# A change to a kernel

A Trainium2 kernel in raw Bass. Each change is traced through the code before it is run; then its result is given, and at the end why.

## The inputs

From the reference program:

~~~python
kernel_name = 'mk_perceiver_d1_seqx_r4_f0b60f'
~~~

The reference program's inputs, by name, type and shape:

~~~text
x: float32 [64, 32, 256]
ctx_768: float32 [64, 257, 192]
L0_xattn_Wq: float32 [256, 256]
L0_xattn_bq: float32 [256]
L0_xattn_Wk: float32 [192, 256]
L0_xattn_bk: float32 [256]
L0_xattn_Wv: float32 [192, 256]
L0_xattn_bv: float32 [256]
L0_xattn_Wo: float32 [256, 256]
L0_xattn_bo: float32 [256]
L0_attn_Wr: float32 [256, 2]
L0_attn_br: float32 [2]
L0_attn_step_bias: float32 [3]
L0_attn_ln1_g: float32 [256]
L0_attn_ln1_b: float32 [256]
L0_attn_ln2_g: float32 [256]
L0_attn_ln2_b: float32 [256]
L0_attn_ls1: float32 [256]
L0_attn_ls2: float32 [256]
L0_attn_Wqkv: float32 [256, 768]
L0_attn_Wout: float32 [256, 256]
L0_attn_Wgate: float32 [256, 256]
L0_attn_Win_ssm: float32 [256, 512]
L0_attn_conv_w: float32 [256, 1, 4]
L0_attn_conv_b: float32 [256]
L0_attn_Wout_ssm: float32 [256, 256]
L0_attn_Wg: float32 [256, 8]
L0_attn_W1: float32 [8, 256, 512]
L0_attn_W2: float32 [8, 512, 256]
L0_attn_W3: float32 [8, 256, 512]
L0_ffn_Wr: float32 [256, 8]
L0_ffn_br: float32 [8]
L0_ffn_W1: float32 [8, 256, 1024]
L0_ffn_b1: float32 [8, 1024]
L0_ffn_W2: float32 [8, 1024, 256]
L0_ffn_b2: float32 [8, 256]
~~~

## The kernel

This version passes the check below. Parts that the changes do not touch are left out, as marked.

~~~python
from contextlib import ExitStack
import numpy as np
import concourse.bass as bass
from concourse import mybir
F32 = mybir.dt.float32
I32 = mybir.dt.int32
U32 = mybir.dt.uint32
F32R = mybir.dt.float32r
ALU = mybir.AluOpType
ACT = mybir.ActivationFunctionType
AXX = mybir.AxisListType.X
P = 128
B, L, D = 64, 32, 256
S, DC = 257, 192
H, HD = 16, 16
N = B * L
# ... lines 17 to 85 left out
def rest_of_context(pool, o, b, par, slot):
    pool.wait_ge(o["ch_ready"], b * 2 + 2)
    pool.tensor_tensor(o["cs"][:, par, 1, :, 0:S], o["ctx"][:, slot, :, par, :], o["cs"][:, par, 0, :, 0:S],
                       ALU.subtract).then_inc(o["cr_ready"], 1)
def query_phase(nc, io, xs, qs, finite, o, xw, csum, eps, load_early):
    with ExitStack() as st:
        p = Mem(nc, st)
        ident = p.sb("qa_ident", [P, P])
# ... lines 94 to 120 left out
        def _(sp):
            for c in range(4):
                sp.dma_start(xs[:, 4 * c:4 * c + 4, :],
                             io["x"].rearrange("(t p) d -> p t d", p=P)[:, 4 * c:4 * c + 4, :]).then_inc(x_loaded[c], 16)
                if c == 1:
                    sp.dma_start(ident[:], io["c_ident"]).then_inc(w_loaded, 16)
# ... lines 127 to 132 left out
        def _(pool):
# ... lines 134 to 142 left out
            for n, (a, ws) in enumerate(((xw["Wk"], o["wks"]), (xw["Wv"], o["wvs"]))):
                pool.wait_ge(o["wh_ready"], 3 * n + 2)
                pool.tensor_tensor(ws[:, 1, :], a[:, 0, :], ws[:, 0, :], ALU.subtract).then_inc(o["wl_ready"], 1)
                pool.wait_ge(o["wl_ready"], 2 * n + 1)
                pool.tensor_tensor(ws[64:P, 2, :], a[64:P, 1, :], ws[64:P, 2, :], ALU.subtract).then_inc(o["wl_ready"], 1)
# ... lines 148 to 154 left out
        def _(dve):
# ... lines 156 to 166 left out
            def scales(h):
                g = slice(HT * h, HT * h + HT)
                dve.wait_ge(sqrt_ready, h + 1)
                rsqrt_refined(dve, rt[:, g], rs[:, g], tmp[:, g], step, 5 * h, ve[:, g])
            def rest(c):
                for h in range(2):
                    dve.wait_ge(q_stored, 2 * c + h + 1)
                    part = [qs[:, a, h, 512 * c:512 * c + 512] for a in range(2)]
                    dve.scalar_tensor_tensor(out=part[1], in0=qp[:, c % 2, h, :], scalar=bq[:, h:h + 1], in1=part[0],
                                             op0=ALU.add, op1=ALU.subtract,
                                             accum_out=finite[:, 2 * B + 2 * c + h:2 * B + 2 * c + h + 1]
                                             ).then_inc(rest_stored, 1)
            def normalise(c):
                if c >= 2:
                    dve.wait_ge(tp_ready, 2 * c - 2)
                for j in range(4):
                    t = 4 * c + j
                    dve.tensor_scalar(xn[:, c % 2, j, :], xs[:, t, :], mv[:, t, 0:1], rs[:, t:t + 1],
                                      ALU.subtract, ALU.mult).then_inc(xn_ready, 1)
# ... lines 186 to 212 left out
        def _(act):
            def root(h):
                g = slice(T // 2 * h, T // 2 * h + T // 2)
# ... lines 216 to 220 left out
            for c in range(4):
                if c == 1:
                    act.wait_ge(xw.loaded, xw.total)
                    for a, ws in ((xw["Wk"], o["wks"]), (xw["Wv"], o["wvs"])):
                        for k in range(2):
                            act.activation(ws[:, 2 * k, :], a[:, k, :], ACT.Copy).then_inc(o["wh_ready"], 1)
                        act.activation(ws[0:64, 3, :], a[0:64, 1, :], ACT.Copy).then_inc(o["wh_ready"], 1)
                if c == 2:
                    act.wait_ge(o["pad_ready"], 1)
                    act.activation(o["cs"][:, :, :, :, S].rearrange("p a b c -> p (a b c)"), o["pad"][:], ACT.Copy
                                   ).then_inc(o["ch_pad_ready"], 1)
                    act.wait_ge(o["ctx_loaded"][0], 48)
                    for b in range(2):
                        for k in range(2):
                            act.activation(o["cs"][:, b, 0, k, 0:S], o["ctx"][:, 0, k, b, :], ACT.Copy,
# ... lines 236 to 241 left out
        def _(pe):
            pe.wait_ge(w_loaded, 48)
            def turn(c):
# ... lines 245 to 247 left out
                for k in range(2):
                    for j in range(4):
                        mm = pe.transpose(tp[:, c % 2, k, P * j:P * j + P], xn[:, c % 2, j, P * k:P * k + P], ident[:])
# ... lines 251 to 279 left out
def cross_attention_phase(nc, io, w, xs, qs, oT, finite, csum, mean, vlx, o, load_late, retired):
    with ExitStack() as st:
# ... lines 282 to 284 left out
        ident, istack, mask64, maskj = w["c_ident"], w["c_istack"], w["c_mask64"], w["c_maskj"]
# ... lines 286 to 346 left out
        def static(b):
            return isinstance(b, int)
# ... lines 349 to 368 left out
        def _(pe):
            pe.wait_ge(w.loaded, w.total)
            def project_k(b, par):
# ... lines 372 to 374 left out
                for h in range(2):
# ... lines 376 to 380 left out
                    out, c = kvp[:, (par + h) % 2, 0:SE], slice(P * h, P * h + P)
# ... lines 382 to 398 left out
            def scores(b, par):
                pe.wait_ge(q_ready, b * 2 + 2)
                for h in range(2):
# ... lines 402 to 405 left out
                    for n, (a, c) in enumerate(((0, 0), (0, 1), (1, 0))):
                        for j in range(2):
                            rows = slice(64 * j, 64 * j + 64)
# ... lines 409 to 411 left out
            def turn(b, par, h):
                pe.wait_ge(exp_ready, b * 4 + (2 * h + 2))
                pe.wait_ge(pT_ready, b * 2 + h)
                for g in (2 * h, 2 * h + 1):
                    for t in range(2):
                        c = (2 * (g % 2) + t) * P
                        mm = pe.transpose(ptp[:, c:c + P], pr[:, par, g, P * t:P * t + P], ident[:])
# ... lines 419 to 478 left out
        def _(pool):
# ... lines 480 to 484 left out
            def groups(a):
                return a.rearrange("p (g c) -> p g c", g=G)
# ... lines 487 to 490 left out
            def last_value(b, par, vs):
# ... lines 492 to 497 left out
                pool.tensor_tensor(groups(tl[:]), groups(vb[:, vs, :]), spread(plast[:, par, :]),
                                   ALU.mult).then_inc(tl_ready, 1)
            def normalise(b, par):
# ... lines 501 to 507 left out
                pool.tensor_tensor(groups(on[:]), groups(ol[:]), spread(rinv[:, par, :]), ALU.mult).then_inc(on_ready, 1)
# ... lines 509 to 531 left out
        def _(act):
# ... lines 533 to 539 left out
            def high_context(b, par, slot):
                if static(b):
                    act.wait_ge(ctx_loaded[slot], 48 * (b // 4 + 1))
                elif par == 0:
# ... lines 544 to 546 left out
                for k in range(2):
                    act.activation(cs[:, par, 0, k, 0:S], ctx[:, slot, k, par, :], ACT.Copy,
# ... lines 549 to 554 left out
            def store_v(b, par, vs):
# ... lines 556 to 558 left out
                act.activation(v[:, vs, :, :, :, 0:32].rearrange("p t g j c -> p (t g j) c"),
                               kvp[:, par, :].rearrange("p (n c) -> p n c", c=32), ACT.Copy).then_inc(v_ready, 1)
# ... lines 561 to 575 left out
        def _(dve):
            dve.wait_ge(w.loaded, w.total)
            def rest_k(b, par, h):
                dve.wait_ge(kh_ready, b * 2 + h + 1)
                dve.scalar_tensor_tensor(out=kT[:, par, 1, h, :], in0=kvp[:, (par + h) % 2, 0:SE], scalar=bk[:, h:h + 1],
                                         in1=kT[:, par, 0, h, :], op0=ALU.add, op1=ALU.subtract,
# ... lines 582 to 659 left out
def constants():
    p = np.arange(P)
    return {
# ... lines 663 to 668 left out
        "c_route": np.concatenate([
            (p[:, None] < p) - 1.0, np.ones((P, P)), np.tile(p % T != 0, (P, 1)), np.tile(np.arange(E), (P, 1)),
            np.tile(CAP * np.arange(E), (P, 1)), np.tile(CAP * np.arange(1, E + 1), (P, 1)),
# ... lines 672 to 700 left out
def merge_phase(nc, w, rc, oT, finite, mean, xs, xin, nT, idle, base, base_written, base_added, load_early):
    with ExitStack() as st:
        p = Mem(nc, st)
        wo, g1, b1, ident, ones = w["Wo"], w["g1"], w["b1"], rc["ident"], rc["ones"]
# ... lines 705 to 761 left out
        def _(pe):
# ... lines 763 to 773 left out
            def turn(i):
# ... lines 775 to 778 left out
                for k in range(2):
                    for j in range(GT):
                        mm = pe.transpose(tp[:, i % 2, k, P * j:P * j + P], xh[:, GT * i + j, P * k:P * k + P], ident[:])
# ... lines 782 to 789 left out
        def _(dve):
# ... lines 791 to 812 left out
            def scales(h):
                dve.wait_ge(step, link.n)
                g = slice(HT * h, HT * h + HT)
# ... lines 816 to 825 left out
            def normalise(dst, a, t, ready):
                dve.tensor_scalar(dst[:, t, :], xs[:, t, :], mv[:, t, 0:1], rs[:, a, t:t + 1],
                                  ALU.subtract, ALU.mult).then_inc(ready, 1)
# ... lines 829 to 849 left out
        def _(act):
            def root(h):
                g = slice(HT * h, HT * h + HT)
# ... lines 853 to 891 left out
def state_space_phase(nc, w, nT, xb_, sg, r_all, base_added, load_early):
    with ExitStack() as st:
# ... lines 894 to 984 left out
        def _(act):
            act.wait_ge(w.loaded, w.total)
            def step(s, par):
                act.wait_ge(x_ready, s + 1)
                act.wait_ge(conv, s * 8)
                act.activation(xp[:, :, :, 3:], xb[:].rearrange("p h (b q) -> p h b q", q=L), ACT.Copy).then_inc(x_stored, 1)
# ... lines 991 to 1038 left out
def add_share(pool, base, share, i):
    g = slice(GT * i, GT * i + GT)
    return pool.dma_start(base[0:N, :].rearrange("(p t) d -> p t d", p=P)[:, g, :], share[:, g, :], accum_op=ALU.add)
def self_attention_weights(io, m, rc, mw):
    w = Early(m, "aw_")
    w.add("c_mask4", [P, 4], (whole, io["c_mask4"]))
    w.tensors.update(c_ident=rc["ident"], ls1=mw["ls1"])
# ... lines 1046 to 1048 left out
def self_attention_phase(nc, w, rc, nT, sg, r_all, alpha, xb, stats, idle, ws, base, base_added, retired):
    with ExitStack() as st:
        p = Mem(nc, st, clear=True)
        p.sems += retired
        ident, mask4 = w["c_ident"], w["c_mask4"]
# ... lines 1054 to 1087 left out
        def placed(j, par):
            rows = slice(L * j, L * j + L)
# ... lines 1090 to 1092 left out
        def _(pe):
            pe.wait_ge(w.loaded, w.total)
            pe.wait_ge(woutl_ready, 1)
            def step(t, par):
# ... lines 1097 to 1106 left out
                if there(t, 1):
# ... lines 1108 to 1111 left out
                    for g in range(G):
                        mm = pe.transpose(pb[:, g, :], es[:, 4 * g:4 * g + 4, :].rearrange("p h k -> p (h k)"), ident[:])
                    mm.then_inc(pt_ready, 1)
                if there(t, 0):
                    for h in range(2):
                        for b in range(4):
                            for r in range(2):
                                rows = slice(64 * r, 64 * r + 64)
# ... lines 1120 to 1187 left out
        def _(act):
# ... lines 1189 to 1195 left out
            def share(c):
                act.wait_ge(xb_ready, c + 1)
                act.activation(sg[:, bass.ds(c, 1), :].rearrange("p t c -> p (t c)"),
                               xb[:, bass.ds(c, 1), :].rearrange("p t c -> p (t c)"), ACT.Copy,
                               scale=ws[:, bass.ds(c, 1)]).then_inc(sg_ready, 1)
            def copy_rows(c):
                if there(c, 1):
                    act.wait_ge(v_ready, c)
                act.activation(nS[:], nT[:, :, bass.ds(c * P, P)], ACT.Copy).then_inc(nS_ready, 1)
            def store_queries_and_keys(c, par):
# ... lines 1206 to 1208 left out
                act.activation(qkT[:, par], qkb[:], ACT.Copy).then_inc(qk_stored, 1)
            def step(t, par):
                if there(t, 0):
# ... lines 1212 to 1214 left out
                    for j in range(3):
                        dst, src = placed(j, par)
                        act.activation(dst, src, ACT.Copy).then_inc(va_placed, 1)
                if there(t, -1):
                    store_queries_and_keys(t + 1, 1 - par)
                if there(t, 1):
# ... lines 1221 to 1223 left out
                    act.activation(pT[:], pb[:], ACT.Copy).then_inc(pT_stored, 1)
# ... lines 1225 to 1236 left out
        def _(dve):
# ... lines 1238 to 1248 left out
            link(dve.tensor_tensor(rem[:, 1, :], rem[:, 0, :], w1[:], ALU.subtract))
# ... lines 1250 to 1253 left out
            def step(t, par):
                if there(t, 0):
# ... lines 1256 to 1261 left out
                    dve.tensor_tensor(es[:].rearrange("p (r h) k -> p r h k", r=2), scores,
                                      mx[:].rearrange("p (r h) -> p r h", r=2).unsqueeze(3).to_broadcast([P, 2, H // 2, L]),
                                      ALU.subtract).then_inc(es_ready, 1)
# ... lines 1265 to 1290 left out
E = 8
F1 = 512
F2 = 1024
CAP = 2 * N // E
# ... lines 1295 to 1301 left out
def routing_constants(io, m):
    w = Early(m, "rc_")
    w.add("route", [P, sum(n for _, n in ROUTE)], (whole, io["c_route"]))
    at = 0
    for name, n in ROUTE:
        w.tensors[name] = w["route"][:, at:at + n]
        at += n
    w.add("ident", [P, P], (whole, io["c_ident"]))
# ... lines 1310 to 1351 left out
def first_router_phase(nc, io, rc, eps, x, stats, rows, xh, lg, share, base, base_added, rs, shift, xd_ready, xa_ready, rows_written,
                       top, sel, sel_ready):
    with ExitStack() as st:
        p = Mem(nc, st)
        ident, gb, iota, ones, wg = rc["ident"], rc["gb"], rc["iota"], rc["ones"], rc["Wg"]
# ... lines 1357 to 1400 left out
        def _(act):
            act.wait_ge(var_ready, 1)
            act.activation(rt[:], mv[:, :, 1], ACT.Sqrt, bias=eps[:, 0:1]).then_inc(sqrt_ready, 1)
            def store_turned(i, k):
                act.wait_ge(tp_ready, 2 * i + k + 1)
                act.activation(xT[:, i, k, :], tp[:, i % 2, k, :], ACT.Copy).then_inc(xT_ready, 1)
            def store_logits(i):
                act.wait_ge(lp_ready, i + 1)
                act.activation(lgT[:, i, :], lp[:, i % 2, 0:P], ACT.Copy).then_inc(lgT_ready, 1)
# ... lines 1410 to 1423 left out
        def _(pe):
            def turn(i):
                if i >= 2:
                    pe.wait_ge(xT_ready, 2 * i - 2)
                for k in range(2):
                    for j in range(GT):
                        mm = pe.transpose(tp[:, i % 2, k, P * j:P * j + P], x[:, GT * i + j, P * k:P * k + P], ident[:])
# ... lines 1431 to 1440 left out
            def turn_logits(i):
                pe.wait_ge(lgT_ready, i + 1)
                pe.transpose(lq[:, i // 2, P * (i % 2):P * (i % 2) + P], lgT[:, i, :], ident[:]).then_inc(lq_ready, 1)
# ... lines 1444 to 1463 left out
        def _(dve):
# ... lines 1465 to 1470 left out
            dve.sem_inc(var_ready, 1)
# ... lines 1472 to 1480 left out
            for t in range(GT):
                dve.tensor_scalar(xh[:, t, :], x[:, t, :], mv[:, t, 0:1], rs[:, t:t + 1],
                                  ALU.subtract, ALU.mult).then_inc(xd_ready, 1)
# ... lines 1484 to 1489 left out
def route_phase(nc, pre, rc, top, sel, sel_ready, weight, te, source, target, place_of, lg, capped, load, opening, early_work, scalar_work, gather,
                weight_ready=None, first=None):
    J, M2 = J2 if capped else J1, 2 * T
    with ExitStack() as st:
# ... lines 1494 to 1500 left out
        nt, tb, tx = sb("nt", [P, E]), sb("tb", [P, E]), sb("tx", [P, E])
# ... lines 1502 to 1531 left out
        def _(act):
# ... lines 1533 to 1544 left out
            act.activation(values[:, :, 0, :], in_tile[:], ACT.Copy, scale=p1[:, 0:1]).then_inc(v0_ready, 1)
# ... lines 1546 to 1562 left out
        def _(dve):
# ... lines 1564 to 1567 left out
            if capped:
                dve.tensor_tensor(z[:], top[:, :, 1], top[:, :, 0], ALU.subtract).then_inc(exp_in, 1)
# ... lines 1570 to 1573 left out
            else:
                dve.tensor_tensor(lg[:], lg[:], top[:, :, 0:1].to_broadcast([P, T, E]), ALU.subtract).then_inc(exp_in, 1)
                dve.tensor_tensor(z[:], top[:, :, 1], top[:, :, 0], ALU.subtract).then_inc(exp_in, 1)
# ... lines 1577 to 1588 left out
            else:
# ... lines 1590 to 1592 left out
                link(dve.tensor_tensor_scan(out=tb[:], data0=ones[:, 0:E], data1=nt[:], initial=0.0,
                                            op0=ALU.mult, op1=ALU.add))
                link(dve.tensor_tensor(tx[:], tb[:], nt[:], ALU.subtract))
# ... lines 1596 to 1610 left out
            for c in range(4):
                part = slice(T // 2 * c, T // 2 * c + T // 2)
                dve.tensor_tensor(at_slot[:, part], lows[:].unsqueeze(1).to_broadcast([P, T // 2, P]),
                                  place[:, part].unsqueeze(2).to_broadcast([P, T // 2, P]), ALU.is_equal).then_inc(at_ready, 1)
            if not capped:
                link(dve.tensor_tensor(ge[:], tiles[0:1, 0:J1].unsqueeze(2).to_broadcast([1, J1, E]),
                                       tb[0:1, :].unsqueeze(1).to_broadcast([1, J1, E]), ALU.is_ge))
# ... lines 1618 to 1652 left out
def first_experts_buffers(m, w13, w2, places):
    at = {name: m.nc.alloc_sbuf_tensor_at("e1_" + name, [P, n * E, F1], F32R, offset=offset)
          for (name, n), offset in zip((("w1h", 2), ("w3h", 2), ("w13l", 4)), places)}
    return {"w13": w13, "w2": w2, **at, "x": m.sb("e1_x", [P, 2, D]),
            "x_loaded": [m.sem(f"e1_x_loaded{i}") for i in range(2)], "w1h_ready": m.sem("e1_w1h_ready"),
            "w3h_ready": m.sem("e1_w3h_ready"), "w3l_ready": m.sem("e1_w3l_ready")}
def high_w1_of(act, b, e):
    act.activation(b["w1h"][:, 2 * e:2 * e + 2, :], b["w13"][:, 4 * e:4 * e + 2, :], ACT.Copy).then_inc(b["w1h_ready"], 1)
def high_w3_of(act, b, e):
    act.activation(b["w3h"][:, 2 * e:2 * e + 2, :], b["w13"][:, 4 * e + 2:4 * e + 4, :], ACT.Copy).then_inc(b["w3h_ready"], 1)
def rest_w3_of(dve, b, e):
    dve.wait_ge(b["w3h_ready"], e + 1)
    dve.tensor_tensor(b["w13l"][:, 4 * e + 2:4 * e + 4, :], b["w13"][:, 4 * e + 2:4 * e + 4, :], b["w3h"][:, 2 * e:2 * e + 2, :],
                      ALU.subtract).then_inc(b["w3l_ready"], 1)
# ... lines 1667 to 1670 left out
def first_experts_phase(nc, rc, rows, base, shares, source, target, place_of, te, b, weight, lg, ws):
    with ExitStack() as st:
# ... lines 1673 to 1676 left out
        ident, gb, ls2 = rc["ident"], rc["gb"], rc["ls2"]
        xT = p.sb("e1_xT", [P, 2, P])
        xTs = p.sb("e1_xTs", [P, 2, 2, 2, P], F32R)
        s = p.sb("e1_s", [P, F1])
        h = p.sb("e1_h", [P, F1])
        hTs = p.sb("e1_hTs", [P, 2, 4, P], F32R)
        y = p.sb("e1_y", [P, 2, D])
        tb = p.ps("e1_tb", [P, 2, P])
        ab = p.ps("e1_ab", [P, F1])
        bb = p.ps("e1_bb", [P, F1])
        hb = p.ps("e1_hb", [P, 4, P])
# ... lines 1688 to 1697 left out
        t_ready = p.sem("e1_t_ready")
        xT_ready = p.sem("e1_xT_ready")
        xh_ready = p.sem("e1_xh_ready")
        xl_ready = p.sem("e1_xl_ready")
# ... lines 1702 to 1707 left out
        h_ready = p.sem("e1_h_ready")
        ht_ready = p.sem("e1_ht_ready")
        hh_ready = p.sem("e1_hh_ready")
        hl_ready = p.sem("e1_hl_ready")
# ... lines 1712 to 1717 left out
        def static(j):
            return isinstance(j, int)
# ... lines 1720 to 1727 left out
        def _(pool):
# ... lines 1729 to 1732 left out
            for j in range(J1 + 1):
                if j + 2 < J1:
                    pool.wait_ge(t_ready, j + 1)
# ... lines 1736 to 1750 left out
        def _(pe):
            def loads_of(j, par):
                return 16 * (j // 2 + 1) if static(j) else j * 8 + (16 if par == 0 else 8)
            def turn_x(j, par):
                pe.wait_ge(x_loaded[par], loads_of(j, par))
                pe.wait_ge(xT_ready, j * 2)
                for k in range(2):
                    mm = pe.transpose(tb[:, k, :], x[:, par, P * k:P * k + P], ident[:])
                mm.then_inc(t_ready, 1)
            def hidden(bank, par, high, low, at):
                for k in range(2):
                    for a, part in PARTS:
                        w = high[:, bass.ds(at[0] + k, 1), :] if part == 0 else low[:, bass.ds(at[1] + k, 1), :]
                        mm = pe.matmul(bank[:], xTs[:, par, a, k, :], w.rearrange("p a f -> p (a f)"),
                                       start=(k == 0 and (a, part) == (0, 0)), stop=(k == 1 and part == 1))
                return mm
            def step(j, par):
                if there(j, 0):
                    e = pe.value_load(te[0:1, bass.ds(j, 1)], min_val=0, max_val=E - 1)
                    pe.wait_ge(xl_ready, j + 1)
# ... lines 1771 to 1774 left out
                if there(j, 1):
                    pe.wait_ge(h_ready, j)
                    pe.wait_ge(hl_ready, j - 1)
                    for f in range(4):
                        mm = pe.transpose(hb[:, f, :], h[:, P * f:P * f + P], ident[:])
# ... lines 1780 to 1782 left out
                if there(j, 0):
                    pe.wait_ge(h_ready, j)
# ... lines 1785 to 1787 left out
                if there(j, 1):
                    pe.wait_ge(hh_ready, j)
                    pe.wait_ge(hl_ready, j)
                    pe.wait_ge(y_ready, j - 1)
                    pe.wait_ge(w2l_ready, j)
                    for f in range(4):
                        for a, part in PARTS:
                            mm = pe.matmul(yb[:], hTs[:, a, f, :], w2s[:, 1 - par, part, f, :],
# ... lines 1796 to 1800 left out
        def _(act):
            def turn_x(j, par):
                act.wait_ge(t_ready, j + 1)
                act.wait_ge(xl_ready, j)
                for k in range(2):
                    act.activation(xT[:, k, :], tb[:, k, :], ACT.Identity,
# ... lines 1807 to 1810 left out
                act.activation(xTs[:, par, 0], xT[:], ACT.Copy).then_inc(xh_ready, 1)
            def high_w2(j, par):
# ... lines 1813 to 1815 left out
                act.activation(w2s[:, par, 0], w2[:, bass.ds(e * 4, 4), :], ACT.Copy).then_inc(w2h_ready, 1)
            def step(j, par):
                if there(j, 1):
                    act.wait_ge(ht_ready, j)
                    act.wait_ge(yb_ready, j - 1)
                    act.activation(hTs[:, 0], hb[:], ACT.Copy).then_inc(hh_ready, 1)
                if there(j, -1):
                    turn_x(j + 1, 1 - par)
                if there(j, 0):
                    act.wait_ge(a_ready, j + 1)
                    act.wait_ge(h_ready, j)
# ... lines 1827 to 1840 left out
        def _(dve):
# ... lines 1842 to 1849 left out
            def rest_w1(e):
                dve.wait_ge(w1h_ready, e + 1)
                dve.tensor_tensor(w13l[:, 4 * e:4 * e + 2, :], w13[:, 4 * e:4 * e + 2, :], w1h[:, 2 * e:2 * e + 2, :],
                                  ALU.subtract).then_inc(w1l_ready, 1)
            def rest_w2(j, par):
                e = dve.value_load(te[0:1, bass.ds(j, 1)], min_val=0, max_val=E - 1)
                dve.wait_ge(w2h_ready, j + 1)
                dve.tensor_tensor(w2s[:, par, 1], w2[:, bass.ds(e * 4, 4), :], w2s[:, par, 0], ALU.subtract).then_inc(w2l_ready, 1)
            def rest_x(j, par):
                dve.wait_ge(xh_ready, j + 1)
                dve.tensor_tensor(xTs[:, par, 1], xT[:], xTs[:, par, 0], ALU.subtract).then_inc(xl_ready, 1)
            def step(j, par):
                if there(j, 1):
                    dve.wait_ge(hh_ready, j)
                    dve.tensor_tensor(hTs[:, 1], hb[:], hTs[:, 0], ALU.subtract).then_inc(hl_ready, 1)
                if there(j, -1):
                    rest_x(j + 1, 1 - par)
                if there(j, 0):
# ... lines 1868 to 1871 left out
                    dve.tensor_tensor(h[:], bb[:], s[:], ALU.mult).then_inc(h_ready, 1)
# ... lines 1873 to 1895 left out
def second_router_phase(nc, io, rc, eps, base, x2, xh, xb, rs, shift, xh_ready, top, sel, sel_ready):
    with ExitStack() as st:
        p = Mem(nc, st)
        ident, iota, ones, raw, br = rc["ident"], rc["iota"], rc["ones"], rc["F_Wr"], rc["F_br"]
# ... lines 1900 to 1937 left out
        def _(act):
# ... lines 1939 to 1942 left out
            def normalise(i):
                normalise_rows(act, xh, x2, shift, rs, range(GT * i, GT * i + GT), xh_ready)
            def store_turned(i):
                if i >= 2:
                    act.wait_ge(lp_ready, i - 1)
                for k in range(2):
                    act.wait_ge(tp_ready, 2 * i + k + 1)
                    act.activation(xT[:, i % 2, k, :], tp[:, i % 2, k, :], ACT.Copy).then_inc(xT_ready, 1)
            def store_logits(i):
                act.wait_ge(lp_ready, i + 1)
                act.activation(lgT[:, i, :], lp[:, i % 2, 0:P], ACT.Copy).then_inc(lgT_ready, 1)
# ... lines 1954 to 1969 left out
        def _(pe):
            def turn(i):
# ... lines 1972 to 1974 left out
                for k in range(2):
                    for j in range(GT):
                        mm = pe.transpose(tp[:, i % 2, k, P * j:P * j + P], x2[:, GT * i + j, P * k:P * k + P], ident[:])
# ... lines 1978 to 1987 left out
            def turn_logits(i):
                pe.wait_ge(lgT_ready, i + 1)
                pe.transpose(lq[:, i // 2, P * (i % 2):P * (i % 2) + P], lgT[:, i, :], ident[:]).then_inc(lq_ready, 1)
# ... lines 1991 to 2009 left out
        def _(dve):
# ... lines 2011 to 2017 left out
            def variances(h):
# ... lines 2019 to 2023 left out
                dve.sem_inc(var_ready, 1)
                link(dve.tensor_scalar(ve[:, HT * h:HT * h + HT], mv[:, HT * h:HT * h + HT, 1], EPS, None, ALU.add))
            def scales(h):
                g = slice(HT * h, HT * h + HT)
# ... lines 2028 to 2053 left out
def second_experts_buffers(m):
    b = {"w": (m.sb("e2_w1", [P, 2, 2, F2]), m.sb("e2_w2", [P, 2, F2 // P, D])),
         "w1s": m.sb("e2_w1s", [P, 2, 2, F2], F32R), "w2s": m.sb("e2_w2s", [P, 2, 2, F2 // P, D], F32R),
         "x": m.sb("e2_x", [P, 2, CAP // P, D + 2])}
    for name in ("w_loaded", "x_loaded"):
        b[name] = [m.sem(f"e2_{name}{i}") for i in range(2)]
    b["first_loaded"] = [m.sem(f"e2_first_loaded{i}") for i in range(CAP // P)]
    for name in ("w1h_ready", "w2h_ready"):
        b[name] = m.sem("e2_" + name)
    return b
def split_first_weights(act, b, eps, spare):
    act.wait_ge(b["w_loaded"][0], 32)
    for k in range(2):
        act.activation(b["w1s"][:, 0, k, :], b["w"][0][:, 0, k, :], ACT.Copy).then_inc(b["w1h_ready"], 1)
    for c in range(2):
        m = slice(F2 // P // 2 * c, F2 // P // 2 * c + F2 // P // 2)
        act.activation(b["w2s"][:, 0, 0, m, :], b["w"][1][:, 0, m, :], ACT.Copy).then_inc(b["w2h_ready"], 1)
    act.activation(spare[:, 0:1], eps[:], ACT.Gelu)
def second_experts_phase(nc, io, rc, rows, x2, source, target, first, b):
    ST = CAP // P
    M = F2 // P
    HB = 4
    w, w_loaded = b["w"], b["w_loaded"]
    w1, w2 = w
    w1s, w2s, x, x_loaded, first_loaded, w1h_ready, w2h_ready = [b[n] for n in (
        "w1s", "w2s", "x", "x_loaded", "first_loaded", "w1h_ready", "w2h_ready")]
    ident, b1 = rc["ident"], rc["F_b1"]
    with ExitStack() as st:
        p = Mem(nc, st)
        b2 = p.sb("e2_b2", [P, 2, D])
        xTs = p.sb("e2_xTs", [P, 2, 2, CAP], F32R)
        h = p.sb("e2_h", [P, HB, CAP])
        hTs = p.sb("e2_hTs", [P, 2, M, CAP], F32R)
        y = p.sb("e2_y", [P, 2, ST, D])
        wt = p.sb("e2_wt", [P, 2, ST])
        ws = p.sb("e2_ws", [P, 2, ST])
        b2w = p.sb("e2_b2w", [P, 2, ST, D])
        tb = p.ps("e2_tb", [P, 2, CAP])
        hb = p.ps("e2_hb", [P, HB, CAP])
        yb = p.ps("e2_yb", [P, 2, 512])
        b_loaded = [p.sem(f"e2_b_loaded{i}") for i in range(2)]
        y_written = [p.sem(f"e2_y_written{i}") for i in range(2)]
        t_ready = p.sem("e2_t_ready")
        xh_ready = p.sem("e2_xh_ready")
        first_high = p.sem("e2_first_high")
        xl_ready = p.sem("e2_xl_ready")
        w1l_ready = p.sem("e2_w1l_ready")
        w2l_ready = p.sem("e2_w2l_ready")
        hb_ready = p.sem("e2_hb_ready")
        h_ready = p.sem("e2_h_ready")
        hh_ready = p.sem("e2_hh_ready")
        hl_ready = p.sem("e2_hl_ready")
        yb_ready = p.sem("e2_yb_ready")
        y_ready = p.sem("e2_y_ready")
        wt_ready = p.sem("e2_wt_ready")
        ws_ready = p.sem("e2_ws_ready")
        b2w_ready = p.sem("e2_b2w_ready")
        out_written = p.sem("e2_out_written")
        block = st.enter_context(nc.Block(no_gpsimd_drain=True))
        def experts(eng, step):
            for e in range(E):
                step(e, e % 2)
        def static(e):
            return isinstance(e, int)
        def uses(e, par, each):
            return each * (e // 2 + 1) if static(e) else e * (each // 2) + (each if par == 0 else each // 2)
        @block.sync
        def _(sp):
            def load(e, par):
                sp.dma_start(b2[:, par, :], io["F_b2"][bass.ds(e, 1), :].partition_broadcast(P).rearrange("p a d -> p (a d)")).then_inc(b_loaded[par], 16)
            for e in range(2):
                load(e, e)
            sp.wait_ge(t_ready, 2)
            load_second_experts(sp, io, w, w_loaded, 1, 1)
            sp.dma_start(io["out"].rearrange("(t p) d -> p t d", p=P), x2[:]).then_inc(out_written, 16)
            def step(e, par):
                if not static(e) or e + 2 < E:
                    sp.wait_ge(w2l_ready, e * 2 + 2)
                    sp.wait_ge(w2h_ready, e * 2 + 2)
                    load_second_experts(sp, io, w, w_loaded, e + 2, par)
                if not static(e) or e + 2 < E:
                    sp.wait_ge(y_ready, e * ST + ST)
# ... lines 2136 to 2141 stand in the diff
                for s in range(ST):
# ... lines 2143 to 2150 stand in the diff
                    pe.wait_ge(xl_ready, e * 2)
                    for s in range(ST):
# ... lines 2153 to 2171 stand in the diff
                if not static(e) or e + 1 < E:
                    turn_x(e + 1, 1 - par)
                pe.wait_ge(w2h_ready, e * 2 + 2)
                pe.wait_ge(w2l_ready, e * 2 + 2)
                for s in range(ST):
                    if not (static(e) and e == 0 and s < 2):
# ... lines 2178 to 2185 stand in the diff
                    mm.then_inc(yb_ready, 1)
            turn_first()
            experts(pe, step)
        @block.scalar
# ... lines 2190 to 2197 stand in the diff
                if not (static(e) and e < 2):
                    act.wait_ge(yb_ready, e * ST - ST)
                for c in range(2):
                    m = slice(M // 2 * c, M // 2 * c + M // 2)
                    act.activation(w2s[:, par, 0, m, :], w2[:, par, m, :], ACT.Copy).then_inc(w2h_ready, 1)
            def scale_b2(e, par):
                act.wait_ge(b_loaded[par], uses(e, par, 16))
                act.wait_ge(ws_ready, e + 1)
                if not (static(e) and e < 2):
                    act.wait_ge(y_ready, e * ST - ST)
# ... lines 2208 to 2220 stand in the diff
                if not static(e) or e + 1 < E:
# ... lines 2222 to 2229 stand in the diff
            def gather(e, par):
                for s in range(ST):
                    i = e * ST + s
                    gather_rows(pool, x[:, par, s, :], rows, source[:, i:i + 1]).then_inc(x_loaded[par], 16)
            def scatter(e, par):
                if e >= 1:
                    pool.wait_ge(y_written[1 - par], 16 * ST * ((e - 1) // 2 + 1))
                for s in range(ST):
                    i = e * ST + s
                    pool.wait_ge(y_ready, i + 1)
                    add_rows_there(pool, io["out"], target[:, i:i + 1], y[:, par, s, :]).then_inc(y_written[par], 16)
            def choose_weights(e, par):
                if e == 0:
                    for s in range(ST):
                        pool.wait_ge(first_loaded[s], 16)
                else:
                    pool.wait_ge(x_loaded[par], uses(e, par, 16 * ST) - (16 * ST if par == 0 else 0))
                if e >= 1:
                    pool.wait_ge(ws_ready, e)
                for c in range(2):
                    pool.tensor_tensor(wt[:, c, :], x[:, par, :, D + c], first[:, c, e * ST:e * ST + ST], ALU.mult).then_inc(wt_ready, 1)
                pool.wait_ge(wt_ready, e * 2 + 2)
                pool.tensor_tensor(ws[:, par, :], wt[:, 0, :], wt[:, 1, :], ALU.add).then_inc(ws_ready, 1)
            def step(e, par):
                if e >= 1:
                    scatter(e - 1, 1 - par)
                if e + 2 < E:
                    pool.wait_ge(t_ready, e * 2 + 2)
                    pool.wait_ge(ws_ready, e + 1)
                    gather(e + 2, par)
                if e + 1 < E:
                    choose_weights(e + 1, 1 - par)
            gather(1, 1)
            choose_weights(0, 0)
            pool.wait_ge(out_written, 16)
            for e in range(E):
                step(e, e % 2)
            scatter(E - 1, 1)
            for c in range(2):
                pool.wait_ge(y_written[c], 16 * ST * E // 2)
        @block.vector
        def _(dve):
            def rest_w1(e, par):
                for k in range(2):
                    dve.wait_ge(w1h_ready, e * 2 + (k + 1))
                    dve.tensor_tensor(w1s[:, 1, k, :], w1[:, par, k, :], w1s[:, 0, k, :], ALU.subtract).then_inc(w1l_ready, 1)
            def rest_w2(e, par):
                for c in range(2):
                    m = slice(M // 2 * c, M // 2 * c + M // 2)
# ... lines 2279 to 2293 stand in the diff
                for k in range(2):
                    dve.wait_ge(xh_ready, e * 2 + (k + 1))
                    dve.tensor_tensor(xTs[:, 1, k, :], tb[:, k, :], xTs[:, 0, k, :], ALU.subtract).then_inc(xl_ready, 1)
# ... lines 2297 to 2307 stand in the diff
                    dve.wait_ge(y_written[par], uses(e, par, 16 * ST) - 16 * ST)
                for s in range(ST):
                    dve.wait_ge(yb_ready, e * ST + (s + 1))
                    dve.wait_ge(b2w_ready, e * ST + (s + 1))
                    dve.scalar_tensor_tensor(out=y[:, par, s, :], in0=yb[:, s % 2, 0:D], scalar=ws[:, par, s:s + 1],
                                             in1=b2w[:, par, s, :], op0=ALU.mult, op1=ALU.add).then_inc(y_ready, 1)
                    if s == 0 and (not static(e) or e + 1 < E):
                        rest_w1(e + 1, 1 - par)
                    if s == 1 and (not static(e) or e + 1 < E):
                        rest_w2(e + 1, 1 - par)
            rest_w1(0, 0)
            rest_w2(0, 0)
            split_first()
            experts(dve, step)
def next_place(nc):
    return -(-nc.sbuf_base // 32) * 32
def build_program(nc, io):
    with ExitStack() as st:
        m = Mem(nc, st)
        rows1 = nc.dram_tensor("rows1", (N, D), F32, kind="Internal").ap()
        rows2 = nc.dram_tensor("rows2", (N, D + 2), F32, kind="Internal").ap()
        shares = nc.dram_tensor("shares", (2 * N, 1), F32, kind="Internal").ap()
        vlx = nc.dram_tensor("vlx", (B, 4, D), F32, kind="Internal").ap()
        base = nc.dram_tensor("base", (N + P, D), F32, kind="Internal").ap()
        w_loaded = m.sem("w_loaded")
        rows2_written = m.sem("rows2_written")
        base_written = [m.sem(f"base_written{i}") for i in range(NG)]
        base_added = m.sem("base_added")
        weight1 = m.sb("weight1", [P, T, 2])
        ws = m.sb("ws", [P, T])
        lg1 = m.sb("lg1", [P, T, E])
        eps = m.sb("eps", [P, 1])
        te = m.sb("te", [1, J1], I32)
        r_all = m.sb("r_all", [P, T, 2])
        alpha = m.sb("alpha", [P, T])
        stats = m.sb("stats", [P, T, 6])
        rs2, shift2 = [stats[:].rearrange("p t s -> p (t s)")[:, T * i:T * i + T] for i in range(2)]
        weight2_ready, xh2_ready = m.sem("weight2_ready"), m.sem("xh2_ready")
        at_xs_oT = next_place(nc)
        xs_oT = m.sb("xs_oT", [P, T * D + T * (D + 2)])
        xs = xs_oT[:, 0:T * D].rearrange("p (t d) -> p t d", d=D)
        oT = xs_oT[:, T * D:2 * T * D].rearrange("p (k n) -> p k n", k=2)
        xh2 = xs_oT[:, T * D:].rearrange("p (t d) -> p t d", d=D + 2)
        rc = routing_constants(io, m)
        top = m.sb("top", [P, T, 8])
        sel = m.sb("sel", [P, 3, T, E])
        sel_ready = [m.sem(f"sel_ready{i}") for i in range(2)]
        with ExitStack() as s0:
            m0 = Mem(nc, s0)
            finite = m0.sb("finite", [P, 2 * B + 8])
            csum = m0.sb("csum", [P, 2, B])
            mean = m0.sb("mean", [P, 2, B])
            mw = merge_weights(io, m0)
            with ExitStack() as s1:
                m1 = Mem(nc, s1)
                qs = m1.sb("qs", [P, 2, 2, N], F32R)
                xw = cross_attention_weights(io, m1)
                mo = Mem(nc, s1)
                opening = cross_attention_opening(mo)
                retired = query_phase(nc, io, xs, qs, finite, opening, xw, csum, eps, xw.load)
                cross_attention_phase(nc, io, xw, xs, qs, oT, finite, csum, mean, vlx, opening, lambda sp: (mw.load(sp), rc.load(sp)), retired + mo.sems)
            at_nT_xb = next_place(nc)
            nT_xb = m0.sb("nT_xb", [P, 2, T * D])
            nT = nT_xb[:, 0, :].rearrange("p (k n) -> p k n", k=2)
            xb = nT_xb[:, 1, :].rearrange("p (t d) -> p t d", d=D)
            at_w13 = next_place(nc)
            w13 = m0.sb("w13", [P, E * 4, F1])
            w2 = m0.sb("w2", [P, E * 4, D])
            def load_experts(sp):
                for e in range(E):
                    for c, name in enumerate(("W1", "W3")):
                        sp.dma_start(w13[:, 4 * e + 2 * c:4 * e + 2 * c + 2, :],
                                     io[name][e].rearrange("(k p) f -> p k f", p=P)).then_inc(w_loaded, 16)
                    sp.dma_start(w2[:, 4 * e:4 * e + 4, :],
                                 io["W2"][e].rearrange("(k p) d -> p k d", p=P)).then_inc(w_loaded, 16)
            sg = oT[:].rearrange("p k (t c) -> p (k t) c", c=D)
            with ExitStack() as s2:
                m2 = Mem(nc, s2)
                aw = self_attention_weights(io, m2, rc, mw)
                with ExitStack() as s3:
# ... lines 2388 to 2434 left out
        def second_rows(pool):
            pool.wait_ge(rows2_written, 16 * NG)
            for s in range(CAP // P):
# ... lines 2438 to 2478 left out
~~~

## The check

Each version is built for the chip and then run in the instruction-level simulator with its race detector on. The run must end, and the outputs must be finite and agree with the reference within bounds. A version can fail by a data race, a semaphore race, a deadlock, NaN or inf, wrong values, a read of memory that it has not written, or a refusal by the build. The simulator fills memory that was never written with NaN and refuses most reads of bytes that still belong to an earlier tile.

## Change 1, to the kernel above

~~~diff
--- before.py
+++ after.py
@@ -2136,6 +2136,10 @@
                     load(e + 2, par)
             experts(sp, step)
         PARTS = ((0, 0), (0, 1), (1, 0))
+        HALF = CAP // 2
+        def groups(e):
+            return [(n, n % M, slice(HALF * (n // M), HALF * (n // M) + HALF)) for n in range(2 * M)] if e == 0 else [
+                (M + e * M + f, f, slice(0, CAP)) for f in range(M)]
         @block.tensor
         def _(pe):
             def turn_first():
@@ -2143,8 +2147,8 @@
                     pe.wait_ge(first_loaded[s], 16)
                     for k in range(2):
                         mm = pe.transpose(tb[:, k, P * s:P * s + P], x[:, 0, s, P * k:P * k + P], ident[:])
-                        if s == ST - 1:
-                            mm.then_inc(t_ready, 1)
+                    if s % 2 == 1:
+                        mm.then_inc(t_ready, 1)
             def turn_x(e, par):
                 pe.wait_ge(x_loaded[par], uses(e, par, 16 * ST) - (16 * ST if par == 0 else 0))
                 for k in range(2):
@@ -2153,19 +2157,21 @@
                         mm = pe.transpose(tb[:, k, P * s:P * s + P], x[:, par, s, P * k:P * k + P], ident[:])
                     mm.then_inc(t_ready, 1)
             def step(e, par):
-                pe.wait_ge(xh_ready, e * 2 + 2)
-                pe.wait_ge(xl_ready, e * 2 + 2)
+                if e >= 1:
+                    pe.wait_ge(xh_ready, e * 2 + 2)
+                    pe.wait_ge(xl_ready, e * 2 + 2)
                 pe.wait_ge(w1h_ready, e * 2 + 2)
                 pe.wait_ge(w1l_ready, e * 2 + 2)
-                for f in range(M):
-                    if f >= HB:
-                        pe.wait_ge(h_ready, e * M + (f - HB + 1))
-                    elif not (static(e) and e == 0):
-                        pe.wait_ge(h_ready, e * M)
+                for g, f, cols in groups(e):
+                    if e == 0 and f == 0:
+                        pe.wait_ge(xh_ready, g // M + 1)
+                        pe.wait_ge(xl_ready, g // M + 1)
+                    if g >= HB:
+                        pe.wait_ge(h_ready, g - HB + 1)
                     n = 0
                     for k in range(2):
                         for a, b in PARTS:
-                            mm = pe.matmul(hb[:, f % HB, :], w1s[:, a, k, P * f:P * f + P], xTs[:, b, k, :],
+                            mm = pe.matmul(hb[:, f % HB, 0:cols.stop - cols.start], w1s[:, a, k, P * f:P * f + P], xTs[:, b, k, cols],
                                            start=(n == 0), stop=(n == 5))
                             n += 1
                     mm.then_inc(hb_ready, 1)
@@ -2178,8 +2184,11 @@
                         pe.wait_ge(y_ready, e * ST + (s - 1))
                     for f in range(M):
                         if s == 0:
-                            pe.wait_ge(hh_ready, e * M + (f + 1))
-                            pe.wait_ge(hl_ready, e * M + (f + 1))
+                            pe.wait_ge(hh_ready, groups(e)[f][0] + 1)
+                            pe.wait_ge(hl_ready, groups(e)[f][0] + 1)
+                        if e == 0 and s == ST // 2:
+                            pe.wait_ge(hh_ready, M + f + 1)
+                            pe.wait_ge(hl_ready, M + f + 1)
                         for a, b in PARTS:
                             mm = pe.matmul(yb[:, s % 2, 0:D], hTs[:, a, f, P * s:P * s + P], w2s[:, par, b, f, :],
                                            start=(f == 0 and (a, b) == (0, 0)), stop=(f == M - 1 and a == 1))
@@ -2190,8 +2199,8 @@
         def _(act):
             def high_w1(e, par):
                 act.wait_ge(w_loaded[par], uses(e, par, 32))
-                if not (static(e) and e == 0):
-                    act.wait_ge(hb_ready, e * M)
+                if e >= 1:
+                    act.wait_ge(hb_ready, M + e * M)
                 for k in range(2):
                     act.activation(w1s[:, 0, k, :], w1[:, par, k, :], ACT.Copy).then_inc(w1h_ready, 1)
             def high_w2(e, par):
@@ -2208,13 +2217,12 @@
                 for s in range(ST):
                     act.activation(b2w[:, par, s, :], b2[:, par, :], ACT.Copy, scale=ws[:, par, s:s + 1]).then_inc(b2w_ready, 1)
             def step(e, par):
-                for f in range(M):
-                    act.wait_ge(hb_ready, e * M + (f + 1))
-                    if f >= HB:
-                        act.wait_ge(hl_ready, e * M + (f - HB + 1))
-                    elif not (static(e) and e == 0):
-                        act.wait_ge(hl_ready, e * M + (f - HB + 1))
-                    act.activation(h[:, f % HB, :], hb[:, f % HB, :], ACT.Gelu,
+                for g, f, cols in groups(e):
+                    act.wait_ge(hb_ready, g + 1)
+                    if g >= HB:
+                        act.wait_ge(hl_ready, g - HB + 1)
+                    n = cols.stop - cols.start
+                    act.activation(h[:, f % HB, 0:n], hb[:, f % HB, 0:n], ACT.Gelu,
                                    bias=b1[:, bass.ds(e, 1), f:f + 1].rearrange("p a b -> p (a b)")).then_inc(h_ready, 1)
                 if static(e) and e == 0:
                     scale_b2(0, 0)
@@ -2222,8 +2230,10 @@
                     high_w1(e + 1, 1 - par)
                     high_w2(e + 1, 1 - par)
                     scale_b2(e + 1, 1 - par)
-            act.wait_ge(t_ready, 2)
-            act.activation(xTs[:, 0, 1, :], tb[:, 1, :], ACT.Copy).then_inc(first_high, 1)
+            for c in range(2):
+                half = slice(HALF * c, HALF * c + HALF)
+                act.wait_ge(t_ready, c + 1)
+                act.activation(xTs[:, 0, 1, half], tb[:, 1, half], ACT.Copy).then_inc(first_high, 1)
             experts(act, step)
         @block.gpsimd
         def _(pool):
@@ -2279,15 +2289,15 @@
                     dve.wait_ge(w2h_ready, e * 2 + (c + 1))
                     dve.tensor_tensor(w2s[:, par, 1, m, :], w2[:, par, m, :], w2s[:, par, 0, m, :], ALU.subtract).then_inc(w2l_ready, 1)
             def split_first():
-                dve.wait_ge(t_ready, 1)
-                dve.tensor_copy(xTs[:, 0, 0, :], tb[:, 0, :]).then_inc(xh_ready, 1)
-                dve.wait_ge(xh_ready, 1)
-                dve.tensor_tensor(xTs[:, 1, 0, :], tb[:, 0, :], xTs[:, 0, 0, :], ALU.subtract).then_inc(xl_ready, 1)
-                dve.wait_ge(first_high, 1)
-                dve.tensor_tensor(xTs[:, 1, 1, :], tb[:, 1, :], xTs[:, 0, 1, :], ALU.subtract).then_inc(xl_ready, 1)
-                dve.sem_inc(xh_ready, 1)
+                for c in range(2):
+                    half = slice(HALF * c, HALF * c + HALF)
+                    dve.wait_ge(t_ready, c + 1)
+                    dve.tensor_copy(xTs[:, 0, 0, half], tb[:, 0, half]).then_inc(xh_ready, 1)
+                    dve.wait_ge(xh_ready, c + 1)
+                    dve.wait_ge(first_high, c + 1)
+                    dve.tensor_tensor(xTs[:, 1, :, half], tb[:, :, half], xTs[:, 0, :, half], ALU.subtract).then_inc(xl_ready, 1)
             def split_x(e, par):
-                dve.wait_ge(hb_ready, e * M)
+                dve.wait_ge(hb_ready, M + e * M)
                 for k in range(2):
                     dve.wait_ge(t_ready, e * 2 + (k + 1))
                     dve.tensor_copy(xTs[:, 0, k, :], tb[:, k, :]).then_inc(xh_ready, 1)
@@ -2297,11 +2307,12 @@
             def step(e, par):
                 if not (static(e) and e == 0):
                     dve.wait_ge(yb_ready, e * ST)
-                for f in range(M):
-                    dve.wait_ge(h_ready, e * M + (f + 1))
-                    dve.tensor_copy(hTs[:, 0, f, :], h[:, f % HB, :]).then_inc(hh_ready, 1)
-                    dve.wait_ge(hh_ready, e * M + (f + 1))
-                    dve.tensor_tensor(hTs[:, 1, f, :], h[:, f % HB, :], hTs[:, 0, f, :], ALU.subtract).then_inc(hl_ready, 1)
+                for g, f, cols in groups(e):
+                    n = cols.stop - cols.start
+                    dve.wait_ge(h_ready, g + 1)
+                    dve.tensor_copy(hTs[:, 0, f, cols], h[:, f % HB, 0:n]).then_inc(hh_ready, 1)
+                    dve.wait_ge(hh_ready, g + 1)
+                    dve.tensor_tensor(hTs[:, 1, f, cols], h[:, f % HB, 0:n], hTs[:, 0, f, cols], ALU.subtract).then_inc(hl_ready, 1)
                 if not static(e) or e + 1 < E:
                     split_x(e + 1, 1 - par)
                 if not (static(e) and e < 2):
~~~

### Trace

1. Hunks in order.
 - Hunk 1: adds `HALF = CAP // 2` and `groups(e)`.
 - Hunk 2: `turn_first` raises `t_ready` after s=1 and s=3, instead of once per k at s=3 (PSUM `tb`).
 - Hunk 3: PE hidden matmuls run over `groups`, with new waits on `xh_ready`, `xl_ready`, `h_ready`; they write `hb`.
 - Hunk 4: PE output matmuls get new `hh_ready`/`hl_ready` targets (`hTs`).
 - Hunk 5: `high_w1` waits on `hb_ready` with an offset of M.
 - Hunk 6: the ACT Gelu runs over `groups` (`hb`, `h`).
 - Hunk 7: ACT copies `tb[:, 1]` to `xTs` in two halves and raises `first_high` twice.
 - Hunk 8: DVE `split_first` works in halves, one subtract covering both k; `split_x` gets the offset of M.
 - Hunk 9: the DVE split of h runs over `groups`.

2. Sizes. `CAP = 2 * N // E` = 2·2048/8 = 512, so ST=4, M=8, HB=4, HALF=256. `tb` is [P, 2, 512] fp32, where each k is exactly one 2 KiB bank. `hb` is four banks and `yb` two, eight in all. `groups(0)` gives g=0..15 with f=g%8, columns 0:256 for g<8 and 256:512 for g≥8. `groups(1)` gives g=16..23, `groups(7)` gives g=64..71. The numbers are contiguous from 15 to 16.

3. Do the `hb` slots hold? Since f%4 = g%4, group g uses bank g%4. PE at g=4 waits `h_ready` ≥ 1, so Gelu 0 has read bank 0. At g=12 it waits 9; at g=16 it waits 13, and Gelu 12 was the last reader of bank 0. At g=71 it waits 68, Gelu 67. Each reuse is closed by `pe.wait_ge(h_ready, g - HB + 1)`. Writing only columns 0:256 of a bank leaves old columns, but Gelu reads `hb[:, f % HB, 0:n]` with n=256. At e=1 all 512 are written with `start=(n == 0)`.

4. Do the `h` slots hold? ACT at g=4 waits `hl_ready` ≥ 1, and at g=16 waits 13. The DVE subtract of g-4 is the last reader of the slot and itself follows `hh_ready` g-3. Closed at both the e=0/e=1 border and the end.

5. Output matmuls. At e=0, s=0 PE waits `hh_ready`/`hl_ready` ≥ f+1, which covers columns 0:256 of every f; s=0 and s=1 read 0:128 and 128:256. At s=2 the wait is M+f+1 = 9..16, covering 256:512, and s=3 follows. At e=1 the targets are 17..24, since `groups(1)[f][0] + 1` = 16+f+1. DVE overwrites `hTs` at e=1 only after `yb_ready` ≥ 4. These hold.

6. Weight and x reuse. `high_w1(1, 1)` waits `hb_ready` ≥ 16, all of e=0's groups; `high_w1(7, 1)` waits 64, the end of e=6. `split_x(1, 1)` also waits 16 before rewriting `xTs`. All hidden reads of the previous expert are then done.

7. Counts at the opening. `t_ready` still ends at 2, so `sp.wait_ge(t_ready, 2)`, the Pool's `t_ready` ≥ e·2+2 and `split_x`'s 3 and 4 keep their meaning. `xh_ready` and `xl_ready` each end at 2; the dropped `dve.sem_inc(xh_ready, 1)` is replaced by the second copy's increment. PE at g=0 waits 1 and 1. The `xl_ready` step follows `first_high` ≥ 1, so ACT's half of `xTs[:, 0, 1]` is written too. At g=8 the waits are 2. Each semaphore here is raised only by compute instructions of one engine, so no semaphore race appears.

8. Can a cycle form? PE issues turn_first without depending on DVE or ACT. ACT needs `t_ready` 1 and 2; DVE needs those and `first_high`. Then groups 0..3 proceed freely, and 4 onward needs h, which needs hb, which is already issued. `turn_x(1, 1)` comes after g=15, while DVE awaits `t_ready` 3 only after splitting g=15. No cycle.

9. Operands. The subtract of `tb[:, :, half]`, shape [P, 2, 256], has one PSUM input and one SBUF input; the Trainium skill's advanced details page allows a single instruction to read several banks. `xTs[:, 1, :, half]` has the same shape. The 256-column matmul fits one bank. Legal.

10. Who else touches the `tb` banks between the two `t_ready` increments? Old order: the first increment came at s=3, k=0, after the last write to bank k=0, and DVE then read only `tb[:, 0, :]`; bank k=1 was read after 2. New order: the increment comes after s=1, k=1. PE then waits only `first_loaded[2]` and issues `pe.transpose(tb[:, k, P * s:P * s + P], ...)` for s=2, k=0 into bank 0, columns 256:384, then k=1 into bank 1, then s=3 likewise.

11. At the same count of 1, DVE issues `dve.tensor_copy(xTs[:, 0, 0, half], tb[:, 0, half])`, reading bank 0 columns 0:256, and ACT reads `tb[:, 1, half]`, bank 1 columns 0:256. Does any wait keep PE's s=2 or s=3 writes away? `turn_first` has no wait on `xh_ready`, `first_high` or `xl_ready`; its only wait is on a DMA semaphore. Nothing makes those reads wait for `t_ready` 2 either. The byte ranges are disjoint, yet the bank and all four quadrants are the same. The Trainium skill's PSUM page says a TensorE write and a VectorE or ScalarE access of one bank × quadrant at once raises PSUM_COLLISION even with disjoint columns, and that guarding must go by bank, not address.

12. A second pair: DVE's c=0 subtract reads `tb[:, :, half]`, bank 1 included, after `first_high` ≥ 1. ACT's c=1 copy reads bank 1 after `t_ready` ≥ 2 and does not wait for `xl_ready` 1. These two reads are unordered on one bank, and the PSUM page counts read against read as well. DVE's c=1 copy of bank 0 against ACT's c=1 copy of bank 1 is harmless.

13. Later `tb` use: `turn_x(1, 1)` waits `xl_ready` ≥ 2 before rewriting, behind every opening read. The fault is confined to the opening.

14. Weighing. Counts, slots, values and progress all close. What stays open is PE's s=2/s=3 transposes into banks 0 and 1 beside the DVE and ACT reads of the first halves, with the ACT/DVE read pair ranked behind. No printed line orders either. Values would stay right under byte-level accounting, so a pass remains possible only if the overlap is not counted by bank. The forecast is a PSUM bank conflict reported as a data race.

Verdict before the run: it fails with a data race (chance of passing: 22 in 100).

### Result

The version failed with a data race.

~~~text
PsumBankConflict: PSUM bank conflict (core 0): PE WRITE(e2_tb) and the earlier DVE READ(e2_tb) both use PSUM bank 0, partitions 0-31, and nothing orders them: the earlier instruction is DVE instruction #1662 and engine PE is only synchronized with DVE instructions through #1657.
Prior Instruction I-23639 : DVE TensorCopy wait:S[e2_t_ready]>=1 out=[dt.float32r@e2_xTs_set:[[2048, 128], [1, 256]]] in=[dt.float32@e2_tb_set:[[1024, 128], [1, 256]]]  update:S[e2_xh_ready]++1
Current Instruction I-21448 :  PE Matmult wait:S[e2_first_loaded2]>=16 out=[dt.float32@e2_tb_set+256:[[1024, 128], [1, 128]]] in=[dt.float32@rc_ident_set:[[128, 128], [1, 128]], dt.float32@e2_x_set+516:[[2064, 128], [1, 128]]] start_tensor_calc=True stop_tensor_calc=True is_transpose=True tile_size=(128, 128) tile_position=(0, 0) 
~~~

## Trying a fix

Steps 10 and 11 found this fault: the DVE TensorCopy, I-23639, reads `e2_tb` bank 0, columns 0:256, at `e2_t_ready` 1, while PE's I-21448 writes columns 256:384 after only `e2_first_loaded2`. Step 12's ACT/DVE pair on bank 1 needs the same order.

~~~diff
--- before.py
+++ after.py
@@ -2146,4 +2146,6 @@
                 for s in range(ST):
                     pe.wait_ge(first_loaded[s], 16)
+                    if s == ST // 2:
+                        pe.wait_ge(xl_ready, 1)
                     for k in range(2):
                         mm = pe.transpose(tb[:, k, P * s:P * s + P], x[:, 0, s, P * k:P * k + P], ident[:])
~~~

The first DVE subtract raises `xl_ready` after its own copy and after `first_high` 1, so one wait covers all three first-half reads. `t_ready` 2 then follows that subtract, which also orders ACT's second copy. No count changes. The risk of a cycle is small: those reads need only `t_ready` 1 and weights split earlier. A fault in left-out lines, or a later one in the split groups that stayed hidden, remains possible; a pass is likely. Chance of passing: 88 in 100.

The patched version passed the check.

The run confirms that one wait on `xl_ready` 1 orders PE's second-half transposes after the first-half reads, on the simulator; the patched version was not run on a chip. It cures the fault and keeps the split groups. It gives up the overlap of the s=2 and s=3 transposes with the first half's split, an overlap that this bank layout does not allow. Step 12's pair, never reported, was not tested alone. The printed lines show no other place to mend.

## Why change 1 failed

The deciding rule is stated by the Trainium skill's PSUM page and by the message: order goes by bank × 32-partition quadrant, disjoint columns included. In the passing kernel the first `t_ready` increment followed the last write to bank 0, and DVE then read only that bank.

A chip can be harmed: by the PSUM page an actual overlap raises `PSUM_COLLISION`, and the colliding reads return mostly wrong data. How often the two overlap here was not measured.

The trace in hindsight. The forecast was right, and steps 10 and 11 decided it. The result settles the doubt in step 14 whether the check counts by bank. Step 12's second pair is unordered in the failing code but was not reported. The patched version orders it too: PE raises `t_ready` 2 only after DVE's c=0 subtract, so ACT's c=1 copy comes after that read. The deciding steps rest on printed lines.

To carry over. When a semaphore increment is moved earlier so that readers start on part of a PSUM tile, list the writer's remaining writes and check that each one that shares a bank and quadrant with those reads, even at disjoint columns, is ordered after them.
